# A change to a kernel

A Trainium2 kernel in raw Bass. Each change is traced through the code before it is run; then its result is given, and at the end why.

## The kernel

This version passes the check below. Parts that the changes do not touch are left out, as marked.

~~~python
from contextlib import ExitStack
import concourse.bass as bass
from concourse import mybir
P = 128
TILE = 128
# ... lines 6 to 11 stand in the diff
ACT = mybir.ActivationFunctionType
# ... lines 13 to 22 stand in the diff
    NG = attr.shape[0]
    CW = CHUNK * P
    RW = CHUNK * D
    BANK = 512
    COLS = NT * P + WINDOW
    GROUP_LANDED = 16 * TILES
    SHIFT = WINDOW.bit_length() - 1
# ... lines 30 to 35 stand in the diff
            return ctx.enter_context(nc.sbuf_tensor(name, shape, dt))
        def sem(name):
            return ctx.enter_context(nc.semaphore(name))
        tables = [nc.dram_tensor(f"table{k}", [NT * P, D], F32).ap() for k in range(3)]
# ... lines 40 to 69 stand in the diff
            at_[0] += n
            return arena[:, at_[0] - n:at_[0]]
        dst_i = scratch(NG * TILES).bitcast(I32)
        span = scratch(2 * NG)
        span_all = scratch(2 * NG)
        windows_i = scratch(NG).bitcast(I32)
        windows = scratch(NG)
        visits = scratch(NG)
        assert at_[0] <= COLS
        last, minus_first = span_all[:, 0:NG], span_all[:, NG:2 * NG]
        ident = sb("ident", [P, P])
        eps = sb("eps", [P, 1])
# ... lines 82 to 88 left out
        b2a_col = sb("b2a_col", [D, 1])
        w2b_b = sb("w2b_b", [D + 1, D])
# ... lines 91 to 96 stand in the diff
        plan_step = sem("plan_step")
        spans_reduced = sem("spans_reduced")
        plan_ready = sem("plan_ready")
# ... lines 100 to 105 stand in the diff
        hit_built = [sem(f"hit_built{k}") for k in range(3)]
        scattered = [sem(f"scattered{k}") for k in range(3)]
        summed = [sem(f"summed{k}") for k in range(3)]
        attr_loaded = [sem(f"attr_loaded{r}") for r in range(RING)]
        multiplied = sem("multiplied")
        msg_ready = sem("msg_ready")
        msg_used = sem("msg_used")
        sums_staged = [sem(f"sums_staged{k}") for k in range(2)]
        sums_turned = [sem(f"sums_turned{k}") for k in range(2)]
        sums_taken = [sem(f"sums_taken{k}") for k in range(2)]
# ... lines 116 to 131 left out
        def over_groups(eng, body):
            with eng.Fori(0, NG // RING) as n:
                for r in range(RING):
                    body(n * RING + r, n, r)
            for r in range(NG % RING):
                body(NG // RING * RING + r, NG // RING, r)
# ... lines 138 to 141 left out
        def group_plan(eng, g):
            first = eng.value_load(plan[0:1, bass.ds(g, 1), 0:1], min_val=0, max_val=n_nodes)
            count = eng.value_load(plan[0:1, bass.ds(g, 1), 1:2], min_val=1, max_val=n_nodes // WINDOW + 1)
# ... lines 145 to 150 stand in the diff
            return dram.rearrange("(c t p) d -> c p t d", p=P, t=CHUNK)[bass.ds(c, 1)]\
                .rearrange("c p t d -> (c p) t d")
        def rows_at(buffer, c):
            return buffer[:, bass.ds(c * CHUNK, CHUNK), :]
        def flat(buffer):
            return buffer[:].rearrange("p t d -> p (t d)")
        block = ctx.enter_context(nc.Block())
        @block.sync
# ... lines 159 to 165 stand in the diff
                (w_node[:], w1a[0:D, :]), (b1a_all[:], b1a.rearrange("(a d) -> a d", a=1).to_broadcast([P, D])),
                (w1b_b[0:D, :], w1b), (w1b_b[D:D + 1, :], b1b.rearrange("(a d) -> a d", a=1)),
# ... lines 168 to 170 left out
            ):
                sp.dma_start(here, there).then_inc(weights_loaded, 16)
            sp.wait_ge(norm_step[0], 6)
            sp.dma_start(tiled(tables[0]), rows[:]).then_inc(table_stored[0], 16)
# ... lines 175 to 180 stand in the diff
                             rows_at(table_rows.rearrange("p (t d) -> p t d", d=D), c))\
                    .then_inc(table_stored[2], 16)
            def load_attr(g, n, r):
                sp.wait_ge(multiplied, g + 1)
# ... lines 185 to 195 left out
            if REST:
                sp.dma_start(out[FULL * P:n_nodes, :], rows[0:REST, FULL, :]).then_inc(stored, 16)
            sp.wait_ge(stored, 16 * (whole + (FULL > whole * CHUNK) + (REST > 0)))
        @block.gpsimd
# ... lines 200 to 212 stand in the diff
                    pool.wait_ge(indices_staged[k], g + 1)
                    pool.nop(nofuse=True)
                    for j in range(TILES):
                        pool.indirect_dma_start(
# ... lines 217 to 223 stand in the diff
                act.wait_ge(norm_step[k], 5)
                nc.scalar.activation(col_b[:], col_a[:], ACT.Sqrt, bias=eps[:], scale=1.0 / D)\
# ... lines 226 to 232 stand in the diff
                    act.wait_ge(slot_free[k], g + 3)
                    act.nop(nofuse=True)
                    nc.scalar.copy(staged[:, r, :],
                                   flat(src_all)[:, bass.ds((g + RING) * TILES, TILES)])\
                        .then_inc(indices_staged[k], 1)
                    if k == 2:
                        act.wait_ge(msg_used, g + 1)
# ... lines 240 to 258 stand in the diff
            stage_sums(1)
            deviation(1)
            act.wait_ge(norm_step[1], 6)
            def stage_h(c, b):
                act.wait_ge(h_turned, c + 1)
                act.nop(nofuse=True)
                nc.scalar.copy(stage_r[:, b, :], flat(rows)[:, bass.ds(c * RW, RW)]).then_inc(h_staged, 1)
                act.wait_ge(h_turned, c + 3)
                act.wait_ge(projected, c + 1)
                nc.scalar.copy(h_t[:], psum[0:D, 0:CW]).then_inc(h_copied, 1)
# ... lines 269 to 275 stand in the diff
                nc.scalar.copy(stage_r[:, b, :], flat(rows)[:, bass.ds(c * RW, RW)]).then_inc(l_staged, 1)
                act.wait_ge(l_turned, c + 3)
                act.wait_ge(l_hidden, c + 1)
                nc.scalar.copy(h_t[:], bank(4, CW)[0:D, :]).then_inc(l_copied, 1)
# ... lines 280 to 285 left out
        def _(pe):
            def scatter(k, g, values, width):
                first, count, before = group_plan(pe, g)
                with pe.Fori(0, count) as v:
# ... lines 290 to 292 left out
                    for j in range(TILES):
                        mm = pe.matmul(bank(2, WINDOW)[0:width, :], values[:, j, 0:width], hit[:, j, :],
                                       start=(j == 0), stop=(j == TILES - 1))
                    mm.then_inc(scattered[k], 1)
            def by_banks(matmul):
                for a in range(0, CW, BANK):
# ... lines 299 to 312 stand in the diff
                    pe.wait_ge(sums_taken[k], c + 1)
                    pe.nop(nofuse=True)
                    for t in range(CHUNK):
                        mm = pe.transpose(bank(b)[:, t * D:(t + 1) * D], stage_t[:, b, t * P:(t + 1) * P],
# ... lines 317 to 322 left out
            def project(c, b):
# ... lines 324 to 326 left out
                for t in range(CHUNK):
                    mm = pe.transpose(psum[0:D, t * P:(t + 1) * P], stage_r[:, b, t * D:(t + 1) * D], ident[:])
# ... lines 329 to 332 left out
                for t in range(CHUNK):
                    mm = pe.matmul(bank(2 + b)[:, t * D:(t + 1) * D], h_t[:, t * P:(t + 1) * P], w_node[:],
# ... lines 335 to 340 stand in the diff
                pe.wait_ge(slot_free[2], g + 1)
                for j in range(TILES // 2):
                    mm = pe.matmul(bank(r % 2)[:, j * P:(j + 1) * P],
                                   attr_ring[:, r, j * TILE:(j + 1) * TILE], w_attr[:], start=True, stop=True)
                mm.then_inc(multiplied, 1)
# ... lines 346 to 352 stand in the diff
            def layer(c, b):
                pe.wait_ge(l_rows, c + 1)
# ... lines 355 to 384 left out
        def _(dve):
            def norm(k):
# ... lines 387 to 402 left out
                nc.vector.scalar_tensor_tensor(out=rows[:], in0=rows3, scalar=0.0, in1=spread(col_a),
                                               op0=ALU.max, op1=ALU.mult).then_inc(norm_step[k], 1)
            nc.vector.memset(w_attr[:], 0.0).then_inc(consts, 1)
# ... lines 406 to 454 stand in the diff
                        dve.wait_ge(multiplied, g + 1 + RING)
                        dve.wait_ge(gathered[2][r], GROUP_LANDED * (n + 1))
                        dve.wait_ge(msg_ready, g + 1)
# ... lines 458 to 485 stand in the diff
                    dve.nop(nofuse=True)
                    turned = bank(b, RW).rearrange("p (t d) -> p t d", d=D)
                    if k == 0:
                        nc.vector.tensor_copy(rows_at(rows, c), turned).then_inc(sums_taken[0], 1)
                    else:
                        nc.vector.tensor_tensor(rows_at(x_rows, c), rows_at(x_rows, c), turned, ALU.add)\
                            .then_inc(sums_taken[1], 1)
                over_chunks(dve, take)
            dve.wait_ge(sums_taken[1], NCH + 2)
# ... lines 495 to 500 stand in the diff
                nc.vector.tensor_tensor(rows_at(table_rows.rearrange("p (t d) -> p t d", d=D), c),
                                        bank(2 + b, RW).rearrange("p (t d) -> p t d", d=D),
# ... lines 503 to 525 left out
def kernel(x, src, dst, edge_attr_64, L1_gnn_u, L1_gnn_w1a, L1_gnn_b1a, L1_gnn_w1b, L1_gnn_b1b,
# ... lines 527 to 531 left out
    n_nodes, d = x.shape
# ... lines 533 to 535 left out
    n_pad = groups * TILE * TILES - n_edges
# ... lines 537 to 548 stand in the diff
    }
# ... lines 550 to 557 left out
~~~

## The check

Each version is built for the chip and then run in the instruction-level simulator with its race detector on. The run must end, and the outputs must be finite and agree with the reference within bounds. A version can fail by a data race, a semaphore race, a deadlock, NaN or inf, wrong values, a read of memory that it has not written, or a refusal by the build. The simulator fills memory that was never written with NaN and refuses most reads of bytes that still belong to an earlier tile.

## Change 1, to the kernel above

~~~diff
--- before.py
+++ after.py
@@ -6,6 +6,12 @@
 TILES = 8
 RING = 4
 WINDOW = 64
+SPAN = 7
+TPS = 18
+WIDE = 96
+GATHERED = 196
+LAG = 3
+BY_VECTOR = (3, 8, 13)
 CHUNK = 7
 EPS = 1e-5
 ALU = mybir.AluOpType
@@ -13,10 +19,11 @@
 F32 = mybir.dt.float32
 I32 = mybir.dt.int32
 I16 = mybir.dt.int16
+BF16 = mybir.dt.bfloat16
 U32 = mybir.dt.uint32
 AX = mybir.AxisListType
 RMAX = bass.bass_isa.ReduceOp.max
-def gnn_kernel(nc, x, src, dst, attr, w1a, b1a, w1b, b1b, w2a, b2a, w2b, b2b, out):
+def gnn_kernel(nc, x, src, dst, src_c, dst_c, attr, w1a, b1a, w1b, b1b, w2a, b2a, w2b, b2b, out):
     n_nodes, D = out.shape
     NT = x.shape[0] // P
     NCH = NT // CHUNK
@@ -30,6 +37,14 @@
     FULL = n_nodes // P
     REST = n_nodes - FULL * P
     assert NCH * CHUNK == NT and NCH % 2 == 0 and TILES * D <= BANK and RW <= BANK and CW <= 2 * BANK
+    NC = src_c.shape[1]
+    NS = NC // TPS
+    KEYS = SPAN * NT
+    HK = KEYS // 2
+    ACT_TILES = [t for t in range(TPS) if t not in BY_VECTOR]
+    assert NS * TPS == NC and NS % 2 == 0 and NS > 4 and GATHERED >= 2 * NS and GATHERED % RING == 0
+    assert GATHERED * TILES + NC == NG * TILES and HK * 2 == KEYS and HK <= BANK and TPS * SPAN <= P
+    assert RING == 4 and TPS % 2 == 0 and NS <= P
     assert n_nodes < NT * P and WINDOW == 1 << SHIFT and NG % RING and TILE == P
     with ExitStack() as ctx:
         def sb(name, shape, dt=F32):
@@ -40,30 +55,61 @@
         psum = ctx.enter_context(nc.psum_tensor("psum", [P, 8 * BANK], F32))
         def bank(b, width=BANK):
             return psum[:, b * BANK:b * BANK + width]
-        src_all = sb("src_all", [P, NG + RING, TILES], I32)
-        dst_rel = sb("dst_rel", [P, NG, TILES])
-        plan = sb("plan", [P, NG, 4], I32)
-        node_no = sb("node_no", [P, COLS], I16)
+        src_all = sb("src_all", [P, NG + RING, TILES], I16)
+        dst_rel = sb("dst_rel", [P, NG, TILES], I16)
+        plan = sb("plan", [P, NG, 3], I32)
+        number = sb("number", [P, KEYS], I16)
         staged = sb("staged", [P, RING, TILES], U32)
         ring = sb("ring", [P, RING, TILES, D])
-        attr_ring = sb("attr_ring", [P, RING, TILES // 2 * TILE])
+        rel_now = sb("rel_now", [P, TILES])
         hit = sb("hit", [P, TILES, WINDOW])
-        pre = sb("pre", [P, 2, TILES * D])
-        msg = sb("msg", [P, 2, TILES, D + 1])
-        tick = sb("tick", [P, 1])
+        tick = sb("tick", [P, 5])
+        tick_i = sb("tick_i", [P, 1], I32)
+        keys = sb("keys", [P, NS + 1, 2, TPS])
+        keys_now = sb("keys_now", [P, 2, 2, TPS])
+        low_ring = sb("low_ring", [P, RING, P], BF16)
+        key_ring = sb("key_ring", [P, RING, KEYS], BF16)
+        slot_node = sb("slot_node", [P, NS])
+        plan_c = sb("plan_c", [P, NS], I32)
+        wide = sb("wide", [P, 1], I32)
+        parts = sb("parts", [P, D])
+        hit_c = sb("hit_c", [P, WIDE])
+        mask = sb("mask", [P, TPS])
+        part_no = sb("part_no", [P, 1])
+        ones = sb("ones", [P, P])
+        limits = sb("limits", [P, 2, 4])
+        col_min = sb("col_min", [P, TPS])
+        col_max = sb("col_max", [P, TPS])
         x_rows = sb("x_rows", [P, NT, D])
         rows = sb("rows", [P, NT, D])
         arena = sb("arena", [P, COLS])
+        thirds = sb("thirds", [P, NT, 3, D], BF16)
         col_a = sb("col_a", [P, NT])
         col_b = sb("col_b", [P, NT])
         stage_t = sb("stage_t", [D, 2, CW])
-        stage_r = sb("stage_r", [P, 2, RW])
-        h_t = sb("h_t", [D, CW])
         inv_count = stage_t[:, 0, :]
         mean_t = stage_t[:, 1, :]
-        hid_t = sb("hid_t", [D + 1, CW])
+        counts = [flat_[:].rearrange("p t d -> p (t d)").bitcast(BF16) for flat_ in (rows, x_rows)]
+        thirds_f = thirds[:].rearrange("p t a d -> p (t a d)").bitcast(F32)
+        used = [0]
+        def in_thirds(n, partitions=P):
+            used[0] += n
+            assert used[0] <= NT * 3 * D // 2
+            return thirds_f[0:partitions, used[0] - n:used[0]]
+        src_i = in_thirds(NG * TILES).bitcast(I32)
+        dst_t = in_thirds(NC)
+        src_t = in_thirds(NC).bitcast(I32)
+        first_t = in_thirds(NC)
+        used[0] = 0
+        attr_ring = in_thirds(RING * TILES // 2 * TILE).rearrange("p (r e) -> p r e", r=RING)
+        pre = in_thirds(2 * TILES * D).rearrange("p (b e) -> p b e", b=2)
+        msg = in_thirds(2 * TILES * (D + 1)).rearrange("p (b t d) -> p b t d", b=2, t=TILES)
+        stage_r = in_thirds(2 * RW).rearrange("p (b e) -> p b e", b=2)
+        h_t = in_thirds(CW, D)
+        hid_t = in_thirds(CW, D + 1)
         sums = arena[0:D + 1, :]
         work = arena[:, 0:NT * D]
+        LIMITS = 24 + -(-TPS // 4)
         table_rows = arena[:, NT * D:2 * NT * D]
         at_ = [NT * D]
         def scratch(n):
@@ -91,6 +137,7 @@
         dst_loaded = sem("dst_loaded")
         x_loaded = sem("x_loaded")
         src_loaded = sem("src_loaded")
+        src_narrowed = sem("src_narrowed")
         weights_loaded = sem("weights_loaded")
         pool_consts = sem("pool_consts")
         consts = sem("consts")
@@ -100,6 +147,25 @@
         norm_step = [sem(f"norm_step{k}") for k in range(2)]
         std_ready = [sem(f"std_ready{k}") for k in range(2)]
         table_stored = [sem(f"table_stored{k}") for k in range(3)]
+        plan_c_step = sem("plan_c_step")
+        tiles_turned = sem("tiles_turned")
+        firsts_spread = sem("firsts_spread")
+        limits_reduced = sem("limits_reduced")
+        src_c_loaded = sem("src_c_loaded")
+        dst_c_loaded = sem("dst_c_loaded")
+        x_again = sem("x_again")
+        late_consts = sem("late_consts")
+        split_step = [sem(f"split_step{k}") for k in range(2)]
+        sweep_done = [sem(f"sweep_done{k}") for k in range(3)]
+        rel_step = [sem(f"rel_step{k}") for k in range(3)]
+        keys_staged = [sem(f"keys_staged{k}") for k in range(2)]
+        marked = [sem(f"marked{k}") for k in range(2)]
+        counted = [sem(f"counted{k}") for k in range(2)]
+        copied_a = [sem(f"copied_a{k}") for k in range(2)]
+        copied_v = [sem(f"copied_v{k}") for k in range(2)]
+        applied = [sem(f"applied{k}") for k in range(2)]
+        parts_ready = [sem(f"parts_ready{k}") for k in range(2)]
+        placed = [sem(f"placed{k}") for k in range(2)]
         indices_staged = [sem(f"indices_staged{k}") for k in range(3)]
         gathered = [[sem(f"gathered{k}_{r}") for r in range(RING)] for k in range(3)]
         slot_free = [sem(f"slot_free{k}") for k in range(3)]
@@ -145,6 +211,36 @@
             before = eng.value_load(plan[0:1, bass.ds(g, 1), 2:3], min_val=0,
                                     max_val=NG * (n_nodes // WINDOW + 1))
             return first, count, before
+        def tile_copied(eng, k, s, t):
+            if t < 0:
+                s, t = s - 1, t + TPS
+            if t in BY_VECTOR:
+                eng.wait_ge(copied_v[k], s * len(BY_VECTOR) + BY_VECTOR.index(t) + 2)
+            else:
+                eng.wait_ge(copied_a[k], s * len(ACT_TILES) + ACT_TILES.index(t) + 2)
+        def sums_before(s):
+            return s * 3 - 2 if not isinstance(s, int) or s > 1 else s + 1
+        def tile_counts(t):
+            return psum[:, t % 2 * 2 * BANK:(t % 2 * 2 + 2) * BANK].rearrange("p (a e) -> p a e", a=2)[:, :, 0:HK]
+        def slot_counts(b, t):
+            return counts[b][:, t * KEYS:(t + 1) * KEYS].rearrange("p (a e) -> p a e", a=2)
+        def over_supertiles(eng, body):
+            for b in range(2):
+                body(b, b, 0)
+            with eng.Fori(1, NS // 2) as n:
+                for b in range(2):
+                    body(n * 2 + b, b, n)
+        def over_late_groups(eng, body):
+            with eng.Fori(NS // 2, GATHERED // RING) as n:
+                for r in range(RING):
+                    body(n * RING + r, n, r)
+            assert NS // 2 < GATHERED // RING
+        def either(eng, narrow, gather_all):
+            flag = eng.value_load(wide[0:1, 0:1], min_val=0, max_val=1)
+            with eng.If(flag == 0):
+                narrow()
+            with eng.Else():
+                gather_all()
         def tiled(dram):
             return dram.rearrange("(t p) d -> p t d", p=P)
         def chunk_of(dram, c):
@@ -159,7 +255,9 @@
         def _(sp):
             sp.dma_start(dst_i, dst).then_inc(dst_loaded, 16)
             sp.dma_start(x_rows[:], tiled(x)).then_inc(x_loaded, 16)
-            sp.dma_start(flat(src_all)[:, 0:NG * TILES], src).then_inc(src_loaded, 16)
+            sp.dma_start(dst_t.bitcast(I32), dst_c).then_inc(dst_c_loaded, 16)
+            sp.dma_start(src_t, src_c).then_inc(src_c_loaded, 16)
+            sp.dma_start(src_i, src).then_inc(src_loaded, 16)
             sp.wait_ge(consts, 1)
             for here, there in (
                 (w_attr[0:D, 0:D], w1a[D:2 * D, :]), (w_attr[D:2 * D, D:2 * D], w1a[D:2 * D, :]),
@@ -175,6 +273,8 @@
             with sp.Fori(0, NCH) as c:
                 sp.wait_ge(sums_taken[0], c + 3)
                 sp.dma_start(chunk_of(tables[1], c), rows_at(rows, c)).then_inc(table_stored[1], 16)
+            sp.wait_ge(sweep_done[1], 1)
+            sp.dma_start(x_rows[:], tiled(x)).then_inc(x_again, 16)
             with sp.Fori(0, NCH) as c:
                 sp.wait_ge(biased, c + 3)
                 sp.dma_start(chunk_of(tables[2], c),
@@ -200,13 +300,23 @@
         def _(pool):
             nc.gpsimd.memset(ident[:], 0.0).then_inc(pool_consts, 1)
             nc.gpsimd.memset(flat(src_all)[:, NG * TILES:], 0).then_inc(pool_consts, 1)
-            nc.gpsimd.iota(node_no[:], pattern=[[1, COLS]], base=0, channel_multiplier=0)\
-                .then_inc(pool_consts, 1)
-            pool.wait_ge(pool_consts, 3)
+            nc.gpsimd.memset(keys[:, NS], 0.0).then_inc(pool_consts, 1)
+            nc.gpsimd.memset(mask[:], 1.0).then_inc(pool_consts, 1)
+            nc.gpsimd.iota(number[:], pattern=[[1, KEYS]], base=0, channel_multiplier=0).then_inc(pool_consts, 1)
+            nc.gpsimd.iota(tick_i[:], pattern=[[0, 1]], base=0, channel_multiplier=1).then_inc(pool_consts, 1)
+            pool.wait_ge(pool_consts, 6)
+            nc.gpsimd.affine_select(out=mask[:], in_=mask[:], compare_op=ALU.is_ge, fill=0.0, base=0,
+                                    pattern=[[-SPAN, TPS]], channel_multiplier=1).then_inc(pool_consts, 1)
+            pool.wait_ge(pool_consts, 7)
+            nc.gpsimd.affine_select(out=mask[:], in_=mask[:], compare_op=ALU.is_ge, fill=0.0, base=SPAN - 1,
+                                    pattern=[[SPAN, TPS]], channel_multiplier=-1).then_inc(pool_consts, 1)
             nc.gpsimd.affine_select(out=ident[:], in_=ident[:], compare_op=ALU.not_equal, fill=1.0, base=0,
                                     pattern=[[-1, P]], channel_multiplier=1).then_inc(pool_consts, 1)
-            pool.wait_ge(plan_step, 4)
+            pool.wait_ge(plan_step, 3)
             nc.gpsimd.partition_all_reduce(span_all, span, P, RMAX).then_inc(spans_reduced, 1)
+            pool.wait_ge(plan_c_step, LIMITS)
+            nc.gpsimd.partition_all_reduce(limits[:, 1], limits[:, 0], P, RMAX).then_inc(limits_reduced, 1)
+            pool.wait_ge(plan_ready, 1)
             for k in range(3):
                 pool.wait_ge(table_stored[k], 16 if k == 0 else 16 * NCH)
                 def gather(g, n, r):
@@ -217,7 +327,14 @@
                             ring[:, r, j, :], None, tables[k],
                             bass.IndirectOffsetOnAxis(ap=staged[:, r, j:j + 1], axis=0),
                         ).then_inc(gathered[k][r], 16)
-                over_groups(pool, gather)
+                def gather_some():
+                    with pool.Fori(0, GATHERED // RING) as n:
+                        for r in range(RING):
+                            gather(n * RING + r, n, r)
+                if k < 2:
+                    either(pool, gather_some, lambda: over_groups(pool, gather))
+                else:
+                    over_groups(pool, gather)
         @block.scalar
         def _(act):
             def deviation(k):
@@ -226,7 +343,7 @@
                     .then_inc(std_ready[k], 1)
             def sweep(k):
                 if k:
-                    act.wait_ge(gathered[k - 1][(NG - 1) % RING], GROUP_LANDED * (NG // RING + 1))
+                    act.wait_ge(sweep_done[k - 1], 1)
                 nc.scalar.copy(staged[:].rearrange("p r t -> p (r t)"), flat(src_all)[:, 0:RING * TILES])\
                     .then_inc(indices_staged[k], RING)
                 def body(g, n, r):
@@ -240,19 +357,57 @@
                         nc.scalar.activation(
                             msg[:, r % 2, :, 0:D], pre[:, r % 2, :].rearrange("p (t d) -> p t d", d=D),
                             ACT.Relu).then_inc(msg_ready, 1)
-                over_groups(act, body)
+                def stage_indices(g, r):
+                    act.wait_ge(scattered[k], g + 1)
+                    act.nop(nofuse=True)
+                    nc.scalar.copy(staged[:, r, :],
+                                   flat(src_all)[:, bass.ds((g + RING) * TILES, TILES)])\
+                        .then_inc(indices_staged[k], 1)
+                def stage_keys(s, b):
+                    if not isinstance(s, int) or s > 1:
+                        act.wait_ge(marked[k], (s - 1) * (2 * TPS))
+                        act.nop(nofuse=True)
+                    nc.scalar.copy(keys_now[:, b].rearrange("p a t -> p (a t)"),
+                                   keys[:, bass.ds(s, 1)].rearrange("p s a t -> p (s a t)"))\
+                        .then_inc(keys_staged[k], 1)
+                def supertile(s, b, n):
+                    stage_keys(s + 1, 1 - b)
+                    for t in range(TPS):
+                        if t in ACT_TILES:
+                            if t == 0 and not (isinstance(s, int) and s < 2):
+                                act.wait_ge(applied[k], s - 1)
+                            act.wait_ge(counted[k], s * TPS + t + 1)
+                            nc.scalar.copy(slot_counts(b, t), tile_counts(t)).then_inc(copied_a[k], 1)
+                        if t == 2 and not (isinstance(s, int) and s == 0):
+                            stage_indices(s * 2 - 1, (2 * b - 1) % RING)
+                        if t == 12:
+                            stage_indices(s * 2, 2 * b)
+                def narrow():
+                    act.wait_ge(split_step[k], 7)
+                    act.wait_ge(table_stored[k], 16 if k == 0 else 16 * NCH)
+                    stage_keys(0, 0)
+                    over_supertiles(act, supertile)
+                    stage_indices(2 * NS - 1, RING - 1)
+                    over_late_groups(act, lambda g, n, r: stage_indices(g, r))
+                if k < 2:
+                    either(act, narrow, lambda: over_groups(act, body))
+                else:
+                    over_groups(act, body)
             def stage_sums(k):
-                act.wait_ge(slot_free[k], NG + 2)
+                act.wait_ge(sweep_done[k], 1)
                 def body(c, b):
                     act.wait_ge(sums_turned[k], c + 1)
                     act.nop(nofuse=True)
                     nc.scalar.activation(stage_t[:, b, :], sums[0:D, bass.ds(c * CW, CW)],
                                          ACT.Relu if k == 0 else ACT.Copy).then_inc(sums_staged[k], 1)
                 over_chunks(act, body)
-            act.wait_ge(consts, 3)
+            act.wait_ge(consts, 2)
             deviation(0)
             act.wait_ge(src_loaded, 16)
-            act.wait_ge(pool_consts, 4)
+            act.wait_ge(pool_consts, 9)
+            nc.scalar.copy(flat(src_all)[:, 0:NG * TILES], src_i).then_inc(src_narrowed, 1)
+            act.wait_ge(src_narrowed, 1)
+            act.wait_ge(plan_ready, 1)
             sweep(0)
             stage_sums(0)
             sweep(1)
@@ -269,7 +424,7 @@
             over_chunks(act, stage_h)
             act.sem_inc(msg_ready, 2)
             sweep(2)
-            act.wait_ge(msg_used, NG + 2)
+            act.wait_ge(sweep_done[2], 1)
             def layer(c, b):
                 act.wait_ge(l_turned, c + 1)
                 act.nop(nofuse=True)
@@ -299,14 +454,80 @@
                     mm = matmul(a, min(CW, a + BANK))
                 return mm
             pe.wait_ge(weights_loaded, 16 * 11)
-            pe.wait_ge(pool_consts, 4)
-            pe.wait_ge(consts, 3)
+            pe.wait_ge(pool_consts, 9)
+            pe.wait_ge(consts, 2)
+            pe.wait_ge(plan_c_step, 1)
+            for q in range(TPS):
+                mm = pe.transpose(psum[0:NS, q * P:(q + 1) * P], dst_t[:, q * NS:(q + 1) * NS], ident[:])
+            mm.then_inc(tiles_turned, 1)
+            pe.wait_ge(plan_c_step, 4)
+            for q in range(0, TPS, 4):
+                cols = min(4, TPS - q) * NS
+                mm = pe.matmul(bank(q // 4, cols), ones[0:NS, :], first_t[0:NS, q * NS:q * NS + cols],
+                               start=True, stop=True)
+            mm.then_inc(firsts_spread, 1)
             pe.wait_ge(plan_ready, 1)
             for k in range(2):
                 def sum_rows(g, n, r):
                     pe.wait_ge(gathered[k][r], GROUP_LANDED * (n + 1))
                     scatter(k, g, ring[:, r], D)
-                over_groups(pe, sum_rows)
+                def place_group(g, n, r, sums_done):
+                    pe.wait_ge(gathered[k][r], GROUP_LANDED * (n + 1))
+                    pe.wait_ge(hit_built[k], g + 1)
+                    pe.wait_ge(summed[k], sums_done)
+                    pe.nop(nofuse=True)
+                    for j in range(TILES):
+                        mm = pe.matmul(bank(6, WINDOW)[0:D, :], ring[:, r, j, :], hit[:, j, :],
+                                       start=(j == 0), stop=(j == TILES - 1))
+                    mm.then_inc(scattered[k], 1)
+                def place_supertile(s, sums_done):
+                    pe.wait_ge(parts_ready[k], s * 2 + 2)
+                    pe.wait_ge(summed[k], sums_done)
+                    pe.nop(nofuse=True)
+                    pe.matmul(bank(7, WIDE)[0:D, :], parts[:], hit_c[:], start=True, stop=True)\
+                        .then_inc(placed[k], 1)
+                def apply(s, b, a, z):
+                    if a == 0:
+                        tile_copied(pe, k, s, BY_VECTOR[-1])
+                        tile_copied(pe, k, s, TPS - 1)
+                        pe.nop(nofuse=True)
+                    weights = counts[b].rearrange("p (s h) -> p s h", h=NT)
+                    for c in range(a, z):
+                        mm = pe.matmul(bank(4 + b, 3 * D), weights[:, :, c],
+                                       thirds[:, c].rearrange("p a d -> p (a d)"),
+                                       start=(c == 0), stop=(c == NT - 1))
+                    if z == NT:
+                        mm.then_inc(applied[k], 1)
+                def supertile(s, b, n):
+                    static = isinstance(s, int)
+                    for t in range(TPS):
+                        pe.wait_ge(marked[k], s * (2 * TPS) + 2 * t + 2)
+                        if not static or s or t >= 2:
+                            tile_copied(pe, k, s, t - 2)
+                        pe.nop(nofuse=True)
+                        slot = (b * TPS + t) % RING
+                        for a in range(2):
+                            mm = pe.matmul(bank(t % 2 * 2 + a, HK), low_ring[:, slot, :],
+                                           key_ring[:, slot, a * HK:(a + 1) * HK], start=True, stop=True)
+                        mm.then_inc(counted[k], 1)
+                        if t >= 1 and not (static and s == 0):
+                            apply(s - 1, 1 - b, NT * (t - 1) // (TPS - 1), NT * t // (TPS - 1))
+                        if t == 3 and not (static and s < 2):
+                            place_supertile(s - 2, sums_before(s) - 1)
+                        if t == 8:
+                            place_group(s * 2, n, 2 * b, sums_before(s) + (0 if static and s == 0 else 1))
+                        if t == TPS - 1:
+                            place_group(s * 2 + 1, n, 2 * b + 1,
+                                        sums_before(s) + (1 if static and s == 0 else 2 if static else 3))
+                def narrow():
+                    pe.wait_ge(split_step[k], 7)
+                    over_supertiles(pe, supertile)
+                    total = sums_before(NS)
+                    apply(NS - 1, 1, 0, NT)
+                    place_supertile(NS - 2, total)
+                    place_supertile(NS - 1, total + 2)
+                    over_late_groups(pe, lambda g, n, r: place_group(g, n, r, g - 2 * NS + total + 3))
+                either(pe, narrow, lambda: over_groups(pe, sum_rows))
                 pe.sem_inc(sums_turned[k], 2)
                 def turn(c, b):
                     pe.wait_ge(sums_staged[k], c + 1)
@@ -335,6 +556,7 @@
                                    start=True, stop=True)
                 mm.then_inc(projected, 1)
             over_chunks(pe, project)
+            pe.wait_ge(late_consts, 1)
             pe.sem_inc(multiplied, RING)
             def messages(g, n, r):
                 pe.wait_ge(attr_loaded[r], 16 * (n + 1))
@@ -346,7 +568,7 @@
                 pe.wait_ge(msg_ready, g + 3)
                 scatter(2, g, msg[:, r % 2], D + 1)
             over_groups(pe, messages)
-            pe.wait_ge(msg_used, NG + 2)
+            pe.wait_ge(sweep_done[2], 1)
             pe.sem_inc(l_turned, 2)
             pe.sem_inc(l_hidden, 1)
             pe.sem_inc(l_out, 1)
@@ -406,49 +628,145 @@
             nc.vector.memset(eps[:], EPS)
             nc.vector.memset(count_all[0:D, :], 0.0)
             nc.vector.memset(count_all[D:D + 1, :], 1.0)
-            nc.vector.memset(hid_t[D:D + 1, :], 1.0)
-            nc.vector.memset(tick[:], 0.0)
-            nc.vector.memset(msg[:, :, :, D:D + 1], 1.0).then_inc(consts, 1)
-            dst_f = flat(dst_rel)
-            dve.wait_ge(dst_loaded, 16)
-            nc.vector.tensor_copy(dst_f, dst_i).then_inc(plan_step, 1)
-            dve.wait_ge(plan_step, 1)
-            nc.vector.tensor_reduce(span[:, 0:NG], dst_rel[:], AX.X, ALU.max).then_inc(plan_step, 1)
-            nc.vector.tensor_reduce(windows, dst_rel[:], AX.X, ALU.min).then_inc(plan_step, 1)
-            dve.wait_ge(plan_step, 3)
-            nc.vector.tensor_scalar(span[:, NG:2 * NG], windows, -1.0, None, ALU.mult).then_inc(plan_step, 1)
-            dve.wait_ge(plan_step, 4)
-            nc.vector.tensor_scalar(eps[:], eps[:], 1.0, None, ALU.mult).then_inc(consts, 1)
+            nc.vector.memset(limits[:, 0], 0.0)
+            nc.vector.memset(ones[:], 1.0).then_inc(consts, 1)
             dve.wait_ge(x_loaded, 16)
             norm(0)
+            dst_3 = dst_i.rearrange("p (g t) -> p g t", t=TILES)
+            dve.wait_ge(dst_loaded, 16)
+            nc.vector.tensor_reduce(span[:, 0:NG], dst_3, AX.X, ALU.max).then_inc(plan_step, 1)
+            nc.vector.tensor_reduce(windows, dst_3, AX.X, ALU.min).then_inc(plan_step, 1)
+            dve.wait_ge(plan_step, 2)
+            nc.vector.tensor_scalar(span[:, NG:2 * NG], windows, -1.0, None, ALU.mult).then_inc(plan_step, 1)
+            dve.wait_ge(dst_c_loaded, 16)
+            nc.vector.tensor_copy(dst_t, dst_t.bitcast(I32)).then_inc(plan_c_step, 1)
+            dve.wait_ge(tiles_turned, 1)
+            turned = psum[0:NS, 0:TPS * P].rearrange("p (q e) -> p q e", e=P)
+            nc.vector.tensor_reduce(col_min[0:NS, :], turned, AX.X, ALU.min).then_inc(plan_c_step, 1)
+            nc.vector.tensor_reduce(col_max[0:NS, :], turned, AX.X, ALU.max).then_inc(plan_c_step, 1)
+            dve.wait_ge(plan_c_step, 3)
+            nc.vector.tensor_tensor(first_t[0:NS, :].rearrange("p (q m) -> p q m", q=TPS),
+                                    ident[0:NS, 0:NS].unsqueeze(1).to_broadcast([NS, TPS, NS]),
+                                    col_min[0:NS, :].unsqueeze(2).to_broadcast([NS, TPS, NS]), ALU.mult)\
+                .then_inc(plan_c_step, 1)
+            nc.vector.tensor_tensor(col_max[0:NS, :], col_max[0:NS, :], col_min[0:NS, :], ALU.subtract)\
+                .then_inc(plan_c_step, 1)
+            dve.wait_ge(plan_c_step, 5)
+            nc.vector.tensor_reduce(limits[0:NS, 0, 0:1], col_max[0:NS, :], AX.X, ALU.max).then_inc(plan_c_step, 1)
+            dve.wait_ge(pool_consts, 9)
+            nc.vector.tensor_tensor(col_b[:, 0:TPS], mask[:], number[:, 0:TPS], ALU.mult).then_inc(plan_c_step, 1)
+            dve.wait_ge(plan_c_step, 7)
+            nc.vector.tensor_reduce(part_no[:], col_b[:, 0:TPS], AX.X, ALU.add).then_inc(plan_c_step, 1)
+            dve.wait_ge(plan_c_step, 8)
+            nc.vector.tensor_scalar(part_no[:], part_no[:], -float(SPAN), None, ALU.mult).then_inc(plan_c_step, 1)
+            dve.wait_ge(plan_c_step, 9)
+            nc.vector.tensor_tensor(part_no[:], part_no[:], tick_i[:], ALU.add).then_inc(plan_c_step, 1)
+            dve.wait_ge(firsts_spread, 1)
+            dve.wait_ge(plan_c_step, 10)
+            for q in range(0, TPS, 4):
+                cols = min(4, TPS - q) * NS
+                nc.vector.tensor_copy(first_t[:, q * NS:q * NS + cols], bank(q // 4, cols))\
+                    .then_inc(plan_c_step, 1)
+            at = 10 + -(-TPS // 4)
+            dve.wait_ge(plan_c_step, at)
+            nc.vector.tensor_tensor(dst_t, dst_t, first_t, ALU.subtract).then_inc(plan_c_step, 1)
+            dve.wait_ge(src_c_loaded, 16)
+            keys_low, keys_high = keys[:, 0:NS, 0, :], keys[:, 0:NS, 1, :]
+            nc.vector.tensor_scalar(work[:, 0:NC].bitcast(I32), src_t, P - 1, None, ALU.bitwise_and)\
+                .then_inc(plan_c_step, 1)
+            nc.vector.tensor_scalar(src_t, src_t, P.bit_length() - 1, None, ALU.logical_shift_right)\
+                .then_inc(plan_c_step, 1)
+            dve.wait_ge(plan_c_step, at + 3)
+            nc.vector.tensor_copy(keys_low, work[:, 0:NC].bitcast(I32).rearrange("p (s t) -> p s t", t=TPS))\
+                .then_inc(plan_c_step, 1)
+            nc.vector.scalar_tensor_tensor(out=keys_high, in0=dst_t.rearrange("p (s t) -> p s t", t=TPS),
+                                           scalar=float(NT), in1=src_t.rearrange("p (s t) -> p s t", t=TPS),
+                                           op0=ALU.mult, op1=ALU.add).then_inc(plan_c_step, 1)
+            firsts = first_t.rearrange("p (s t) -> p s t", t=TPS)
+            nc.vector.tensor_tensor(work[:, NC:2 * NC].rearrange("p (s t) -> p s t", t=TPS), firsts,
+                                    mask[:].unsqueeze(1).to_broadcast([P, NS, TPS]), ALU.mult)\
+                .then_inc(plan_c_step, 1)
+            nc.vector.tensor_copy(plan_c[0:1, :], firsts[0:1, :, 0]).then_inc(plan_c_step, 1)
+            dve.wait_ge(plan_c_step, at + 7)
+            nc.vector.tensor_reduce(slot_node[:], work[:, NC:2 * NC].rearrange("p (s t) -> p s t", t=TPS),
+                                    AX.X, ALU.add).then_inc(plan_c_step, 1)
+            dve.wait_ge(plan_c_step, at + 8)
+            nc.vector.tensor_tensor(slot_node[:], slot_node[:], firsts[:, :, 0], ALU.subtract)\
+                .then_inc(plan_c_step, 1)
+            dve.wait_ge(plan_c_step, at + 9)
+            nc.vector.tensor_scalar(slot_node[:], slot_node[:], part_no[:, 0:1], None, ALU.add)\
+                .then_inc(plan_c_step, 1)
+            dve.wait_ge(plan_c_step, at + 10)
+            slots = TPS * SPAN
+            nc.vector.tensor_reduce(limits[0:slots, 0, 1:2], slot_node[0:slots, :], AX.X, ALU.max)\
+                .then_inc(plan_c_step, 1)
+            nc.vector.tensor_reduce(limits[0:slots, 0, 2:3], slot_node[0:slots, :], AX.X, ALU.min)\
+                .then_inc(plan_c_step, 1)
+            dve.wait_ge(plan_c_step, at + 12)
+            nc.vector.tensor_scalar(limits[0:slots, 0, 2:3], limits[0:slots, 0, 2:3], -1.0, None, ALU.mult)\
+                .then_inc(plan_c_step, 1)
             dve.wait_ge(spans_reduced, 1)
-            nc.vector.tensor_tensor(dst_rel[:], dst_rel[:], minus_first.unsqueeze(2).to_broadcast([P, NG, TILES]),
+            nc.vector.tensor_tensor(dst_rel[:], dst_3, minus_first.unsqueeze(2).to_broadcast([P, NG, TILES]),
                                     ALU.add).then_inc(plan_step, 1)
             nc.vector.tensor_tensor(windows_i, last, minus_first, ALU.add).then_inc(plan_step, 1)
-            dve.wait_ge(plan_step, 6)
+            dve.wait_ge(plan_step, 5)
             nc.vector.tensor_scalar(windows_i, windows_i, SHIFT, None, ALU.logical_shift_right)\
                 .then_inc(plan_step, 1)
+            dve.wait_ge(plan_step, 6)
+            nc.vector.tensor_scalar(windows, windows_i, 1.0, None, ALU.add).then_inc(plan_step, 1)
             dve.wait_ge(plan_step, 7)
-            nc.vector.tensor_scalar(windows, windows_i, 1.0, None, ALU.add).then_inc(plan_step, 1)
+            nc.vector.tensor_reduce(limits[:, 0, 3:4], windows[:, 0:GATHERED], AX.X, ALU.max)\
+                .then_inc(plan_c_step, 1)
+            nc.vector.memset(span[:, 0:NG], 1.0).then_inc(plan_step, 1)
             dve.wait_ge(plan_step, 8)
-            nc.vector.memset(span[:, 0:NG], 1.0).then_inc(plan_step, 1)
-            dve.wait_ge(plan_step, 9)
             nc.vector.tensor_tensor_scan(visits, span[:, 0:NG], windows, 0.0, ALU.mult, ALU.add)\
                 .then_inc(plan_step, 1)
-            dve.wait_ge(plan_step, 10)
+            dve.wait_ge(plan_step, 9)
             nc.vector.tensor_tensor(plan[0:1, :, 2], visits[0:1, :], windows[0:1, :], ALU.subtract)
             nc.vector.tensor_copy(plan[0:1, :, 1], windows[0:1, :])
             nc.vector.tensor_scalar(plan[0:1, :, 0], minus_first[0:1, :], -1.0, None, ALU.mult)\
                 .then_inc(plan_step, 1)
-            dve.wait_ge(plan_step, 11)
-            dve.wait_ge(pool_consts, 4)
-            nc.vector.tensor_copy(tick[:], tick[:]).then_inc(plan_ready, 1)
+            dve.wait_ge(limits_reduced, 1)
+            for i, most in enumerate((SPAN - 1, WIDE - 1, 0, 1)):
+                nc.vector.tensor_scalar(limits[:, 0, i:i + 1], limits[:, 1, i:i + 1], float(most), None,
+                                        ALU.is_gt).then_inc(plan_step, 1)
+            dve.wait_ge(plan_step, 14)
+            nc.vector.tensor_reduce(wide[:], limits[:, 0, :], AX.X, ALU.max).then_inc(plan_step, 1)
+            dve.wait_ge(plan_step, 15)
+            dve.wait_ge(pool_consts, 9)
+            nc.vector.memset(tick[:, 4:5], 0.0).then_inc(plan_ready, 1)
+            def split(k):
+                rest = work.rearrange("p (t d) -> p t d", d=D)
+                step = split_step[k]
+                dve.wait_ge(src_narrowed, 1)
+                nc.vector.tensor_copy(thirds[:, :, 0, :], rows[:]).then_inc(step, 1)
+                dve.wait_ge(step, 1)
+                nc.vector.tensor_tensor(rest, rows[:], thirds[:, :, 0, :], ALU.subtract).then_inc(step, 1)
+                dve.wait_ge(step, 2)
+                nc.vector.tensor_copy(thirds[:, :, 1, :], rest).then_inc(step, 1)
+                dve.wait_ge(step, 3)
+                nc.vector.tensor_tensor(rest, rest, thirds[:, :, 1, :], ALU.subtract).then_inc(step, 1)
+                dve.wait_ge(step, 4)
+                nc.vector.tensor_copy(thirds[:, :, 2, :], rest).then_inc(step, 1)
+                dve.wait_ge(step, 5)
+                dve.wait_ge(table_stored[k], 16 if k == 0 else 16 * NCH)
+                for b in range(2):
+                    nc.vector.memset(counts[b][:, TPS * KEYS:P * NT], 0.0).then_inc(step, 1)
             def sweep(k):
                 width = D if k < 2 else D + 1
                 nc.vector.memset(arena[:], 0.0).then_inc(summed[k], 1)
                 dve.sem_inc(slot_free[k], 2)
+                dve.sem_inc(rel_step[k], 1)
                 if k == 2:
                     dve.sem_inc(msg_used, 2)
+                def window_at(begin, size):
+                    begin = nc.s_assert_within(begin, 0, COLS - size,
+                                               skip_runtime_bounds_check_because="spans end within the nodes")
+                    return sums[0:width, bass.ds(begin, size)]
+                def mark_hits(rel):
+                    nc.vector.tensor_tensor(
+                        hit[:], number[:, 0:WINDOW].unsqueeze(1).to_broadcast([P, TILES, WINDOW]),
+                        rel.unsqueeze(2).to_broadcast([P, TILES, WINDOW]), ALU.is_equal).then_inc(hit_built[k], 1)
                 def body(g, n, r):
                     first, count, before = group_plan(dve, g)
                     if k == 2:
@@ -458,28 +776,109 @@
                         nc.vector.tensor_tensor(pre[:, r % 2, :], bank(r % 2),
                                                 ring[:, r].rearrange("p t d -> p (t d)"), ALU.add)\
                             .then_inc(slot_free[2], 1)
+                    dve.wait_ge(rel_step[k], before + g + 1)
+                    dve.nop(nofuse=True)
+                    nc.vector.tensor_copy(rel_now[:], dst_rel[:, bass.ds(g, 1), :].rearrange("p g t -> p (g t)"))\
+                        .then_inc(rel_step[k], 1)
                     with dve.Fori(0, count) as v:
-                        nc.vector.tensor_tensor(
-                            hit[:],
-                            node_no[:, bass.ds(v * WINDOW, WINDOW)].unsqueeze(1)
-                            .to_broadcast([P, TILES, WINDOW]),
-                            dst_rel[:, bass.ds(g, 1), :].rearrange("p g t -> p (g t)").unsqueeze(2)
-                            .to_broadcast([P, TILES, WINDOW]),
-                            ALU.is_equal).then_inc(hit_built[k], 1)
-                        begin = nc.s_assert_within(first + v * WINDOW, 0, COLS - WINDOW,
-                                                   skip_runtime_bounds_check_because="the span is within the nodes")
-                        window = sums[0:width, bass.ds(begin, WINDOW)]
+                        dve.wait_ge(rel_step[k], before + g + v + 2)
+                        mark_hits(rel_now[:])
+                        dve.wait_ge(hit_built[k], before + v + 1)
+                        nc.vector.tensor_scalar(rel_now[:], rel_now[:], -float(WINDOW), None, ALU.add)\
+                            .then_inc(rel_step[k], 1)
+                        window = window_at(first + v * WINDOW, WINDOW)
                         dve.wait_ge(scattered[k], before + v + 1)
                         dve.wait_ge(summed[k], before + v + 1)
                         dve.nop(nofuse=True)
                         nc.vector.tensor_tensor(window, window, bank(2, WINDOW)[0:width, :], ALU.add)\
                             .then_inc(summed[k], 1)
-                    nc.vector.tensor_copy(tick[:], tick[:]).then_inc(slot_free[k] if k < 2 else msg_used, 1)
-                over_groups(dve, body)
+                    nc.vector.memset(tick[:, 0:1], 0.0).then_inc(slot_free[k] if k < 2 else msg_used, 1)
+                def mark_group(g):
+                    mark_hits(dst_rel[:, bass.ds(g, 1), :].rearrange("p g t -> p (g t)"))
+                def sum_group(g, sums_done):
+                    first = dve.value_load(plan[0:1, bass.ds(g, 1), 0:1], min_val=0, max_val=n_nodes)
+                    window = window_at(first, WINDOW)
+                    dve.wait_ge(scattered[k], g + 1)
+                    dve.wait_ge(summed[k], sums_done)
+                    dve.nop(nofuse=True)
+                    nc.vector.tensor_tensor(window, window, bank(6, WINDOW)[0:D, :], ALU.add)\
+                        .then_inc(summed[k], 1)
+                def add_parts(s, b):
+                    dve.wait_ge(applied[k], s + 1)
+                    dve.nop(nofuse=True)
+                    nc.vector.tensor_reduce(parts[:], bank(4 + b, 3 * D).rearrange("p (a d) -> p d a", a=3),
+                                            AX.X, ALU.add).then_inc(parts_ready[k], 1)
+                    nc.vector.tensor_scalar(hit_c[:], number[:, 0:WIDE], slot_node[:, bass.ds(s, 1)], None,
+                                            ALU.is_equal).then_inc(parts_ready[k], 1)
+                def sum_supertile(s, sums_done):
+                    first = dve.value_load(plan_c[0:1, bass.ds(s, 1)], min_val=0, max_val=n_nodes)
+                    window = window_at(first, WIDE)
+                    dve.wait_ge(placed[k], s + 1)
+                    dve.wait_ge(summed[k], sums_done)
+                    dve.nop(nofuse=True)
+                    nc.vector.tensor_tensor(window, window, bank(7, WIDE)[0:D, :], ALU.add)\
+                        .then_inc(summed[k], 1)
+                def supertile(s, b, n):
+                    static = isinstance(s, int)
+                    dve.wait_ge(keys_staged[k], s + 1)
+                    done = sums_before(s)
+                    for t in range(TPS):
+                        slot = (b * TPS + t) % RING
+                        if not static or s or t >= RING:
+                            dve.wait_ge(counted[k], s * TPS + (t - RING + 1))
+                        nc.vector.tensor_scalar(low_ring[:, slot, :], number[:, 0:P], keys_now[:, b, 0, t:t + 1],
+                                                None, ALU.is_equal).then_inc(marked[k], 1)
+                        nc.vector.tensor_scalar(key_ring[:, slot, :], number[:], keys_now[:, b, 1, t:t + 1],
+                                                None, ALU.is_equal).then_inc(marked[k], 1)
+                        u = t - LAG
+                        if u in BY_VECTOR:
+                            if u == BY_VECTOR[0] and not (static and s < 2):
+                                dve.wait_ge(applied[k], s - 1)
+                            dve.wait_ge(counted[k], s * TPS + u + 1)
+                            nc.vector.tensor_copy(slot_counts(b, u), tile_counts(u)).then_inc(copied_v[k], 1)
+                        if t == 1 and not (static and s < 2):
+                            add_parts(s - 2, b)
+                        if t == 2 and not (static and s == 0):
+                            sum_group(s * 2 - 1, done)
+                            done = done + 1
+                        if t == 4:
+                            mark_group(s * 2)
+                        if t == 7 and not (static and s < 2):
+                            sum_supertile(s - 2, done)
+                            done = done + 1
+                        if t == 11:
+                            sum_group(s * 2, done)
+                            done = done + 1
+                        if t == 13:
+                            mark_group(s * 2 + 1)
+                def late_group(g, n, r):
+                    mark_group(g)
+                    sum_group(g, g - 2 * NS + sums_before(NS) + 3)
+                def narrow():
+                    dve.sem_inc(copied_a[k], 1)
+                    dve.sem_inc(copied_v[k], 1)
+                    over_supertiles(dve, supertile)
+                    total = sums_before(NS)
+                    sum_group(2 * NS - 1, total)
+                    add_parts(NS - 2, 0)
+                    sum_supertile(NS - 2, total + 1)
+                    add_parts(NS - 1, 1)
+                    sum_supertile(NS - 1, total + 2)
+                    over_late_groups(dve, late_group)
+                if k < 2:
+                    either(dve, narrow, lambda: over_groups(dve, body))
+                else:
+                    over_groups(dve, body)
+                nc.vector.memset(tick[:, 1 + k:2 + k], 0.0).then_inc(sweep_done[k], 1)
             for k in range(2):
                 if k:
                     dve.wait_ge(sums_staged[0], NCH)
+                    dve.wait_ge(sums_taken[0], NCH + 2)
+                split(k)
+                dve.wait_ge(split_step[k], 7)
                 sweep(k)
+                if k:
+                    dve.wait_ge(x_again, 16)
                 dve.sem_inc(sums_taken[k], 2)
                 def take(c, b):
                     dve.wait_ge(sums_turned[k], c + 3)
@@ -495,6 +894,8 @@
             dve.wait_ge(table_stored[1], 16 * NCH)
             norm(1)
             dve.sem_inc(biased, 2)
+            nc.vector.memset(hid_t[D:D + 1, :], 1.0)
+            nc.vector.memset(msg[:, :, :, D:D + 1], 1.0).then_inc(late_consts, 1)
             def bias(c, b):
                 dve.wait_ge(projected, c + 2)
                 dve.nop(nofuse=True)
@@ -537,12 +938,17 @@
     def by_partition(index, fill):
         a = _np.concatenate([_np.asarray(index), _np.full(n_pad, fill, _np.asarray(index).dtype)])
         return _np.ascontiguousarray(a.reshape(groups, TILE, TILES).transpose(1, 0, 2).reshape(TILE, -1))
+    def by_tile(index, fill):
+        a = _np.concatenate([_np.asarray(index), _np.full(n_pad, fill, _np.asarray(index).dtype)])
+        return _np.ascontiguousarray(a.reshape(-1, TILE)[GATHERED * TILES:].T)
     attr = _np.concatenate([_np.asarray(edge_attr_64), _np.zeros((n_pad, d), _np.float32)])
     attr = attr.reshape(groups, TILE, TILES // 2, 2, d).transpose(0, 3, 4, 2, 1)
     arrays = {
         "x": _np.concatenate([_np.asarray(x), _np.zeros((node_rows - n_nodes, d), _np.float32)]),
         "src": by_partition(src, 0),
         "dst": by_partition(dst, n_nodes),
+        "src_c": by_tile(src, 0),
+        "dst_c": by_tile(dst, n_nodes),
         "attr": _np.ascontiguousarray(attr.reshape(groups, 2 * d, TILES // 2 * TILE)),
         "w1a": L1_gnn_w1a, "b1a": L1_gnn_b1a, "w1b": L1_gnn_w1b, "b1b": L1_gnn_b1b,
         "w2a": L1_gnn_w2a, "b2a": L1_gnn_b2a, "w2b": L1_gnn_w2b, "b2b": L1_gnn_b2b,
~~~

### Trace

1. The hunks, in order.
- Constants `SPAN=7`, `TPS=18`, `WIDE=96`, `GATHERED=196`, `LAG=3`, `BY_VECTOR`; new inputs `src_c`, `dst_c`; `NS`, `KEYS`, `HK`.
- Buffers: `src_all`, `dst_rel` become I16. `thirds` hosts `src_i`, `dst_t`, `src_t`, `first_t`, later `attr_ring` to `hid_t`. `counts` aliases `rows` and `x_rows`.
- New semaphores; helpers `tile_copied`, `sums_before`, `either`.
- SP: three index loads, reload `x_again`.
- Pool: `pool_consts` runs to 9, `limits` all-reduce, `gather_some`.
- ACT: narrows `src`, stages keys and indices, copies banks 0-3.
- PE: plan transposes, counting (banks 0-3), `apply` (4-5), placing (6, 7).
- DVE: plan on `plan_c_step`, `split`, `rel_now`, supertile loop, late memsets.
- Host: `by_tile`.

2. Shapes. The input sizes are left out. `NT=84`, `NG=313`, `NC=936`, `NS=52`, `D=64` meet the printed asserts and serve as running numbers: `KEYS=588`, `HK=294`. `thirds` holds 8064 words; the first tenants take 2504+3·936=5312, the second 2048+1024+1040+3·896=6800. `counts[b]` has 128·84 bf16 columns: 126·84 copied, the rest zeroed in `split`. The printed SBUF tensors sum to about 167 KB, far under the limit.

3. Counters. `pool_consts`: six increments, then 7, 8, 9, matching the waits. `consts`: `w_attr` 1, `ones` 2, and the printed waits drop to 2. `plan_c_step`: 10, five copies give `at=15`, then 18, 22, 23, 24, 25, 27, 28, and the `limits[:, 0, 3:4]` reduce gives 29 = `LIMITS` = 24+5. `plan_step`: 3, 5, 6, 7, 8, 9, 10, four compares 14, `wide` 15. Every count agrees.

4. Plan, cross-engine. Does PE's matmul into banks 0-4 hit the reduces of `turned`? It waits `plan_c_step` 4; the fourth increment follows `dve.wait_ge(plan_c_step, 3)`. `first_t` is overwritten after `firsts_spread`, and `dst_t` after `tiles_turned`. `limits[:, 0]` is memset before `consts` and rewritten after `limits_reduced`. `split` writes `thirds` after `dve.wait_ge(src_narrowed, 1)`, which covers ACT's read of `src_i`.

5. Plan, neighbours on DVE. After `dve.wait_ge(src_c_loaded, 16)` stand
`tensor_scalar(work[:, 0:NC].bitcast(I32), src_t, P - 1, None, ALU.bitwise_and)` and
`tensor_scalar(src_t, src_t, P.bit_length() - 1, None, ALU.logical_shift_right)`.
The first reads all 936 columns of `src_t` and increments to 17; the second overwrites the same columns. Is the write ordered behind the read? The next wait is `at + 3`=18, after both. The Trainium skill, page "VectorE: DVE Perf Modes", states that an instruction that is not held may start before earlier Vector instructions finish, and that holding comes from a change of start quadrant or a pointer scalar in another quadrant. Both start at partition 0 with immediates, so neither is held. The same shape of hazard on `rel_now` carries `dve.wait_ge(hit_built[k], before + v + 1)` between read and overwrite; this pair carries nothing. That page measures read-after-write only; on whether the detector reports write-after-read within one engine the Trainium skill does not say. The pair runs once on every schedule, before `either`. Finding: an unordered read and write of `src_t`.

6. Other neighbours there. The `first_t` product and `col_max - col_min` share only a read of `col_min`. The four instructions after `at + 3` write `keys_low`, `keys_high`, `work[:, NC:2*NC]` and `plan_c`, all disjoint.

7. `summed` chain. The arena memset gives 1. s=0: group 0 at 1 → 2. s=1: groups 1, 2 → 4 = `sums_before(2)`. s=2: group 3 → 5, supertile 0 → 6, group 4 → 7 = `sums_before(3)`. PE, bank 6: group 2s waits `sums_before(s)+1`, the sum of group 2s−1; group 2s+1 waits 2, 4, then +3. Bank 7: `sums_before(s)-1` is the sum of supertile s−3. Tail with `total=154`: group 103 → 155, supertile 50 → 156, PE places 51 at 156, → 157; late group 104 waits 157 on both engines. Group 195 waits 248.

8. Counting banks. Tile t writes banks 0-1 or 2-3 after `tile_copied(t-2)`. For s=1, t=0: tile 16 of s=0, ACT index 13, wait 15 = 1 seed + 14 copies. For t=5: `copied_v` ≥ 3s+2. The seeds precede the first `marked` increment, hence every copy. DVE copies tile 3 at its t=6, which needs `counted` ≥ 18s+3 and 18s+4 and, from s=2, `applied` ≥ s-1, which PE raises in supertile s-1, so no cycle with PE's tile 5. Ring slot `(b*18+t)%4` repeats over 36 tiles, and `counted ≥ s*18+t-3` frees it.

9. `apply`. The chain for s−1 accumulates in bank `4+(1-b)` with `start` at c=0 alone; other groups use other banks, which meets the rule of the Trainium skill, page "PSUM — Partial Sum Buffer", that two groups open at once in the same bank × quadrant cannot both use `first_mm`. Its previous reader `add_parts(s-3)` precedes marks that PE has waited on. For the last `apply` into bank 5, `add_parts(49)` precedes the marks of tile 17 in s=51. `counts[b]` is refilled behind `applied ≥ s-1` on ACT (t=0) and DVE (u=3). `parts` and `hit_c` are rewritten after `sum_supertile` waited `placed`; `hit` after `sum_group` waited `scattered`.

10. Staging. `stage_keys(s+1)` waits `marked ≥ 36s`; the last one reads `keys[:, NS]`, memset by Pool. `stage_indices(g)` waits `scattered ≥ g+1` and fills slot g%4 for g+4: s=1 gives g=1 slot 1 and g=2 slot 2. The gather into that ring slot waits on it. The removed wait on `gathered[k-1]` is replaced by `sweep_done[k-1]`, which follows the last `scattered` wait.

11. Aliases. `rows` is zeroed and refilled after `table_stored[k]`; `split(1)` follows `sums_taken[0] ≥ NCH+2` and `sums_staged[0] ≥ NCH`. `x_rows` is reloaded after `sweep_done[1]` and read after `x_again`. `attr_ring` loads wait on `multiplied`, seeded after `late_consts`. `rel_step`: seed 1, copy to `before+g+2`, one per visit, next group waits `before'+g+2`.

12. Values and operands. Key = rel·84 + (src>>7), slot = 7t+rel, `slot_node` = first[t] − first[0] + p − 7t. Slots 126-127 carry zero counts. Three bf16 terms restore fp32 closely. Each DVE instruction takes at most one PSUM input, and Pool touches no PSUM. The register-offset pointer scalar `slot_node[:, bass.ds(s, 1)]` and the I32 output of the `wide` reduce break no stated hardware rule, but whether the builder takes them stays open. The body of `norm` is left out.

13. Weighing. Counts, banks and aliases close on printed lines. The one open access is the overwrite of `src_t` directly behind its read, met early and on either branch. A refusal at build over step 12's operands would come earlier but is only possible. The forecast is a data race on `src_t`; should the detector accept write-after-read within DVE, the version would likely pass.

Verdict before the run: it fails with a data race (chance of passing: 33 in 100).

### Result

The version passed the check.

## Why change 1 passed

A near version failed with a data race:

~~~text
RaceCondition: Single-core race (core 0)
READ(tick) without proper synchronization with prior op WRITE(tick) which is DVE instruction #11061, but this READ is only synchronized with DVE instructions through #11058.
Prior Instruction I-9837 : DVE TensorCopy out=[dt.float32@tick_set:[[1, 128], [1, 1]]] in=[dt.float32@tick_set:[[1, 128], [1, 1]]]  update:S[msg_used]++1
Current Instruction I-9838 : DVE TensorCopy out=[dt.float32@tick_set:[[1, 128], [1, 1]]] in=[dt.float32@tick_set:[[1, 128], [1, 1]]]  update:S[sweep_done2]++1
~~~

From that version to this one:

~~~diff
--- before.py
+++ after.py
@@ -64,5 +64,5 @@
         rel_now = sb("rel_now", [P, TILES])
         hit = sb("hit", [P, TILES, WINDOW])
-        tick = sb("tick", [P, 1])
+        tick = sb("tick", [P, 5])
         tick_i = sb("tick_i", [P, 1], I32)
         keys = sb("keys", [P, NS + 1, 2, TPS])
@@ -629,5 +629,4 @@
             nc.vector.memset(count_all[0:D, :], 0.0)
             nc.vector.memset(count_all[D:D + 1, :], 1.0)
-            nc.vector.memset(tick[:], 0.0)
             nc.vector.memset(limits[:, 0], 0.0)
             nc.vector.memset(ones[:], 1.0).then_inc(consts, 1)
@@ -736,5 +735,5 @@
             dve.wait_ge(plan_step, 15)
             dve.wait_ge(pool_consts, 9)
-            nc.vector.tensor_copy(tick[:], tick[:]).then_inc(plan_ready, 1)
+            nc.vector.memset(tick[:, 4:5], 0.0).then_inc(plan_ready, 1)
             def split(k):
                 rest = work.rearrange("p (t d) -> p t d", d=D)
@@ -794,5 +793,5 @@
                         nc.vector.tensor_tensor(window, window, bank(2, WINDOW)[0:width, :], ALU.add)\
                             .then_inc(summed[k], 1)
-                    nc.vector.tensor_copy(tick[:], tick[:]).then_inc(slot_free[k] if k < 2 else msg_used, 1)
+                    nc.vector.memset(tick[:, 0:1], 0.0).then_inc(slot_free[k] if k < 2 else msg_used, 1)
                 def mark_group(g):
                     mark_hits(dst_rel[:, bass.ds(g, 1), :].rearrange("p g t -> p (g t)"))
@@ -871,5 +870,5 @@
                 else:
                     over_groups(dve, body)
-                nc.vector.tensor_copy(tick[:], tick[:]).then_inc(sweep_done[k], 1)
+                nc.vector.memset(tick[:, 1 + k:2 + k], 0.0).then_inc(sweep_done[k], 1)
             for k in range(2):
                 if k:
~~~

The tightest place is the marker instructions on DVE that exist only to increment a semaphore. The change appends one after `over_groups(dve, body)` to raise `sweep_done[k]`. In the near version all markers were `tensor_copy(tick[:], tick[:])`, which reads and writes one column. At the end of sweep 2 the last group's marker (I-9837, `S[msg_used]++1`) wrote `tick`, and the next (I-9838, `S[sweep_done2]++1`) read it with no wait: the reported READ after WRITE.

The rule, from the message: a DVE read of bytes that an earlier DVE instruction wrote needs a synchronizing wait or an explicit drain. The Trainium skill, page "VectorE: DVE Perf Modes", agrees: a same-engine read-after-write can be stale without a semaphore.

This version uses `memset(tick[:, 0:1], 0.0)` and `memset(tick[:, 1 + k:2 + k], 0.0)`. A memset reads nothing, and the neighbours write different columns: 0 against 1, 2 or 3, in `tick` of shape `[P, 5]`. In the kernel before the change the copy in `body` had no such neighbour; between two of them stood the loop's wait on `scattered[k]`, which PE raises for hits that DVE built after the earlier copy, and which likely synchronized it. The wait on `summed[k]` for a group's first window reaches only the add before that copy.

The `bitwise_and` and shift pair on `src_t`, a write after a read in which the second instruction itself reads the same columns that it overwrites, stands in this version and drew no report. That settles nothing for the chip. The value of `tick` feeds no output, so the near version's race was likely harmless there (not run).

The trace in hindsight. Step 5 led to the wrong forecast: "Finding: an unordered read and write of `src_t`." It assumed that an instruction which is not held may overwrite what its predecessor still reads, while admitting that the page it cited measures read-after-write only; step 13 still forecast on that gap. The Trainium skill, page "PSUM — Partial Sum Buffer", states that the VectorE queue is strict FIFO, and no page records harm from a same-engine write after a read. The wait on `hit_built[k]` before the `rel_now` update was taken as proof of a rule. The printed code is not uniform: updates such as `nc.vector.tensor_tensor(col_max[0:NS, :], col_max[0:NS, :], col_min[0:NS, :], ALU.subtract)` wait for producers, and the waits cluster before reads of fresh results.

No step visited the `tick` memsets; step 1 omitted them.

Step 9 holds: for s=3, `apply(2)` may start before `add_parts(1)`, but that one reads the other bank; the reader of its own bank, `add_parts(0)`, which is the step's `add_parts(s-3)`, ran a supertile earlier. Recounts of steps 2, 3, 7 and 8 agree.

To carry over. Where a change adds a DVE instruction only to increment a semaphore, check whether it reads bytes that the preceding DVE instruction wrote. A same-engine write after a read in which the later instruction itself reads exactly the columns that it overwrites, as on `src_t`, drew no report in this run and is weak ground for a race forecast.
